# A change to a kernel

A Trainium2 kernel in raw Bass. Each change is traced through the code before it is run; then its result is given, and at the end why.

## The inputs

The reference program's inputs, by name, type and shape:

~~~text
x: float32 [4, 2048, 512]
ctx_768: float32 [4, 77, 384]
L0_xattn_W_text: float32 [512, 512]
L0_xattn_b_text: float32 [512]
L0_xattn_W_audio: float32 [384, 512]
L0_xattn_b_audio: float32 [512]
L0_xattn_W_out: float32 [512, 512]
L0_xattn_b_out: float32 [512]
L0_xattn_g1: float32 [512]
L0_xattn_beta1: float32 [512]
L0_xattn_g2: float32 [512]
L0_xattn_beta2: float32 [512]
L0_xattn_g_out: float32 [512]
L0_xattn_beta_out: float32 [512]
~~~

## The kernel

This version passes the check below. Parts that the changes do not touch are left out, as marked.

~~~python
from contextlib import ExitStack
import concourse.bass as bass
from concourse import mybir
F32 = mybir.dt.float32
F32R = mybir.dt.float32r
ALU = mybir.AluOpType
ACT = mybir.ActivationFunctionType
AX_X = mybir.AxisListType.X
P = 128
EPS = 1e-5
def cross_attention(nc, x, ctx, w_text, b_text, w_audio, b_audio, w_out, b_out,
                    g1, beta1, g2, beta2, g_out, beta_out, out):
    B, L, D = x.shape
    _, S, DA = ctx.shape
    H = w_text.shape[1]
    KD, KA, KH = D // P, DA // P, H // P
    SCALE = float(H) ** -0.5
    assert D == H == 4 * P and DA % P == 0 and S < P
    T = 2
    ROWS = T * P
    STEPS = B * L // ROWS
    PER_BATCH = L // ROWS
    BS = B * S
    KEYS = [(at, min(P, BS - at)) for at in range(0, BS, P)]
    SW = S + 3
    SC = S + 2
    NX = S + 1
    X_AT, X_ROW = 16, D + 96
    SC_AT = X_AT + D + 1
    HALF = SW + D // 2
# ... lines 31 to 35 left out
    LIN_A, ROOT_A, SCORE_A, NX_A = A_AT, A_AT + 1, A_AT + 2, A_AT + 2 + S
    KEPT = 1.0 - 2.0 ** -12
    with ExitStack() as stack:
        f32 = lambda ap: ap.bitcast(F32)
        def sb(name, shape, dt=F32):
            return stack.enter_context(nc.sbuf_tensor(name, shape, dt))
        def sem(name):
            return stack.enter_context(nc.semaphore(name))
        psT = stack.enter_context(nc.psum_tensor("psT", [P, 512], F32))
        psY = stack.enter_context(nc.psum_tensor("psY", [P, T, 1024], F32))
        psE = stack.enter_context(nc.psum_tensor("psE", [P, 512], F32))
        psO = stack.enter_context(nc.psum_tensor("psO", [P, 512], F32))
        psD = stack.enter_context(nc.psum_tensor("psD", [P, 512], F32))
        B_BANK = (psY[:, 0, 0:512], psY[:, 1, 0:512])
        A_BANK = (psY[:, 0, 512:1024], psY[:, 1, 512:1024])
        ident = sb("ident", [P, P])
        proj = sb("proj", [P, B, KD, ROW_W], F32R)
        wtT = sb("wtT", [P, 2, KH, D], F32R)
        wtT_hi, wtT_lo = wtT[:, 0], wtT[:, 1]
        score_c = sb("score_c", [P, B, SC])
        score_d = psD[:, 0:BS].rearrange("p (b s) -> p b s", b=B)
        floor = psD[:, BS:BS + 2 * T]
        gain = sb("gain", [P, H])
        shift = sb("shift", [P, H])
        neg_half = sb("neg_half", [P, 4])
        xs_rows = sb("xs", [P, B, T, X_ROW])
        xs = xs_rows[:, :, :, X_AT:X_AT + D]
        x_hi = sb("x_hi", [P, 2, T, D], F32R)
        x_lo = sb("x_lo", [P, 2, T, D], F32R)
# ... lines 65 to 71 stand in the diff
        neg_max = sb("neg_max", [P, B, T])
        S_A = P - S
        S_B = S - S_A
        prob = psD[:, BS + 2 * T:BS + 2 * T + T * S].rearrange("p (t s) -> p t s", t=T)
        parts = sb("parts", [P, T, 2 * S], F32R)
        prob_sum = sb("prob_sum", [P, B, T])
        mean_sum = sb("mean_sum", [P, 2, T])
        eps_sum = sb("eps_sum", [P, 2, T])
        inv_sum = sb("inv_sum", [P, B, T])
        parts_t = sb("parts_t", [P, 2, T, 2, P], F32R)
        hid = sb("hid", [P, 2, T, H])
        shift2 = sb("shift2", [P, B, T])
        zs = sb("zs", [P, B, T, H])
        waste_dve = sb("waste_dve", [P, 4, H + 32], mybir.dt.bfloat16)
        waste_act = sb("waste_act", [P, 2, H], mybir.dt.bfloat16)
# ... lines 87 to 90 left out
        bt_rows = sb("bt_rows", [P, H])
# ... lines 92 to 97 left out
        root = sb("root", [P, KD])
        root_cols = sb("root_cols", [P, KD], F32R)
# ... lines 100 to 103 left out
        sums = sb("sums", [P, 16])
# ... lines 105 to 108 left out
        vT = sb("vT", [P, KH, BS])
        vT_hi = sb("vT_hi", [P, KH, BS], F32R)
# ... lines 111 to 113 left out
        wo_hi = sb("wo_hi", [P, KH, H], F32R)
        wo_lo = sb("wo_lo", [P, KH, H], F32R)
        kvar = sb("kvar", [P, 4])
        krstd = sb("krstd", [P, 4])
# ... lines 118 to 130 left out
        kT = borrow(1, KH * BS).rearrange("p (k n) -> p k n", k=KH)
# ... lines 132 to 139 left out
        wo = xs_rows[:, 2:4, :, X_AT:X_AT + D].rearrange("p b t d -> p (b t) d")
# ... lines 141 to 146 left out
        root_rows = x_hi[:, 0]
# ... lines 148 to 150 left out
        wo_loaded = [sem(f"wo_loaded{n}") for n in range(2)]
        ctx_loaded, vec_loaded = sem("ctx_loaded"), sem("vec_loaded")
        bt_loaded, bo_loaded = sem("bt_loaded"), sem("bo_loaded")
# ... lines 154 to 159 left out
        vT_psum, vT_ready, vT_hi_ready, vT_lo_ready = sem("vT_psum"), sem("vT_ready"), sem("vT_hi_ready"), sem("vT_lo_ready")
        wc_ready, wtT_psum = sem("wc_ready"), sem("wtT_psum")
        wtT_hi_ready, wtT_lo_ready, lin_ready = sem("wtT_hi_ready"), sem("wtT_lo_ready"), sem("lin_ready")
        bc_ready, cd_cols_ready, pick_ready = sem("bc_ready"), sem("cd_cols_ready"), sem("pick_ready")
# ... lines 164 to 166 left out
        g_psum, g_hi, g_lo = sem("g_psum"), sem("g_hi"), sem("g_lo")
        mean_psum, kc_ready, ksq_ready, kvar_psum = sem("mean_psum"), sem("kc_ready"), sem("ksq_ready"), sem("kvar_psum")
        ksqsum_ready, diag_ready, krows_psum = sem("ksqsum_ready"), sem("diag_ready"), sem("krows_psum")
        kvar_ready, krstd_ready, kn_ready, kT_ready = sem("kvar_ready"), sem("krstd_ready"), sem("kn_ready"), sem("kT_ready")
        kg_hi_ready, kg_lo_ready = sem("kg_hi_ready"), sem("kg_lo_ready")
        wo_hi_ready, wo_ready = sem("wo_hi_ready"), sem("wo_ready")
# ... lines 173 to 177 left out
        gram_sq_ready, gram_dot_ready, kept_ready, left_ready, root_ready = sem("gram_sq_ready"), sem("gram_dot_ready"), sem("kept_ready"), sem("left_ready"), sem("root_ready")
        root_cols_ready, root_psum, root_rows_ready = sem("root_cols_ready"), sem("root_psum"), sem("root_rows_ready")
# ... lines 180 to 182 left out
        W_BANK = (psT[:], B_BANK[0], psD[:], psO[:])
        V_BANK = (A_BANK[0], A_BANK[1], B_BANK[1], psE[:])
        VAL_BANK = (psT[:], B_BANK[0], A_BANK[1])
        KSQ = (kSq0, A_BANK[1][:, 0:BS], B_BANK[1][:, 0:BS], psE[:, 0:BS])
# ... lines 187 to 193 stand in the diff
        xT_psum, x_hi_ready, x_lo_ready = sem("xT_psum"), sem("x_hi_ready"), sem("x_lo_ready")
        projB_psum, proj_psum = sem("projB_psum"), sem("proj_psum")
        part_ready, sc_ready, quad_ready = sem("part_ready"), sem("sc_ready"), sem("quad_ready")
        stat_ready = sem("stat_ready")
# ... lines 198 to 200 left out
        prob_ready = sem("prob_ready")
# ... lines 202 to 204 left out
        mix_psum, hid_ready, sq_ready = sem("mix_psum"), sem("hid_ready"), sem("sq_ready")
        shift2_ready = sem("shift2_ready")
        z_ready, zg_ready, out_ready = sem("z_ready"), sem("zg_ready"), sem("out_ready")
        LAST = STEPS - 1
# ... lines 209 to 215 stand in the diff
        PLACES = ((True, val_a, 0, 0, S), (True, val_a, S, 0, S_A), (True, val_b, 0, S_A, S), (False, val_b, S_B, 0, S))
        def segments(n):
            at, w = KEYS[n]
            for q in range(B):
                for high, dst, row, first, last in PLACES:
                    lo, hi = max(q * S + first, at), min(q * S + last, at + w)
                    if lo < hi:
                        yield high, dst, q, row + lo - q * S - first, lo - at, hi - lo
        SEGMENTS = [sum(1 for n in range(len(KEYS)) for seg in segments(n) if seg[2] == q) for q in range(B)]
        def written_out(body):
            for s in range(1, STEPS):
# ... lines 227 to 244 left out
        def _(sp):
# ... lines 246 to 266 left out
            def body(b, i, live):
# ... lines 268 to 292 left out
                if live(6):
                    q, j = (b - 6) % B, i + (b - 6) // B
                    wait_if_positive(sp, out_ready, T, i, T * (b - 6) + T)
                    dst = out[q, bass.ds(j * ROWS, ROWS), :].rearrange("(p t) d -> p t d", t=T)
# ... lines 297 to 306 left out
            def store(j, t, done, count):
                sp.wait_ge(done, count)
                dst = out[j % B, bass.ds(j // B * ROWS, ROWS), :].rearrange("(p t) d -> p t d", t=T)
# ... lines 310 to 322 left out
        def _(pool):
# ... lines 324 to 347 left out
            nc.gpsimd.memset(f32(root_rows), 0.0).then_inc(zeros_ready, 1)
# ... lines 349 to 352 left out
            nc.gpsimd.tensor_tensor(root[:], gram_left[:], half[:], ALU.pow).then_inc(root_ready, 1)
            def out_lo(k):
                pool.wait_ge(wo_hi_ready, k + 1)
                nc.gpsimd.tensor_tensor(wo_lo[:, k, :], wo[:, k, :], f32(wo_hi[:, k, :]), ALU.subtract).then_inc(wo_ready, 1)
            for k in range(KH):
                out_lo(k)
            def triangle(k):
                pool.wait_ge(pool_own, 5 + 2 * KD)
                pool.wait_ge(g_lo, k + 1)
# ... lines 362 to 373 stand in the diff
            nc.gpsimd.tensor_copy(proj[:, :, :, LIN_A], every_batch(lin[:])).then_inc(lin_hi_ready, 1)
            nc.gpsimd.tensor_copy(proj[:, :, :, ROOT_A], every_batch(f32(root_cols[:]))).then_inc(lin_lo_ready, 1)
            pool.wait_ge(lin_hi_ready, 1)
            nc.gpsimd.tensor_tensor(proj[:, :, :, LIN_B], every_batch(lin[:]), f32(proj[:, :, :, LIN_A]), ALU.subtract).then_inc(lin_lo_ready, 1)
            for k in range(KD):
                pool.wait_ge(turned_ready, k + 1)
                at = SW + k * P
                nc.gpsimd.tensor_tensor(proj[:, 0, k, at:at + P], f32(proj[:, 0, k, at:at + P]), f32(upper[:, k, :]), ALU.add).then_inc(gram_ready, 1)
            pool.wait_ge(gs_loaded, 32)
            nc.gpsimd.tensor_scalar(gain[:], gain[:], float(H) ** 0.5, 0.0, ALU.mult, ALU.add).then_inc(gain_ready, 1)
            pool.wait_ge(gain_ready, 1)
            def gain_of(b, i, t, lag):
                q = (b - lag) % B
                wait_if_positive(pool, z_ready, T, i, T * (b - lag) + t + 1)
                nc.gpsimd.tensor_tensor(zs[:, q, t, :], zs[:, q, t, :], gain[:], ALU.mult).then_inc(zg_ready, 1)
            def shift_of(b, i, t, lag):
                q = (b - lag) % B
                wait_if_positive(pool, zg_ready, T, i, T * (b - lag) + t + 1)
                nc.gpsimd.tensor_tensor(zs[:, q, t, :], zs[:, q, t, :], shift[:], ALU.add).then_inc(out_ready, 1)
            def body(b, i, live):
                if live(2) or live(4):
                    wait_if_positive(pool, stat_ready, 1, i, b - 1)
                    nc.gpsimd.tensor_tensor(rstd[:, b, :], stat_eps[:, b, :], neg_half[:], ALU.pow).then_inc(rstd_ready, 1)
                if live(4):
                    q = (b - 4) % B
                    wait_if_positive(pool, rstd_ready, 1, i, b - 1)
                    nc.gpsimd.tensor_tensor(shift2[:, q, :], sc[:, q, :, NX], rstd[:, b, T:2 * T], ALU.mult).then_inc(shift2_ready, 1)
# ... lines 401 to 404 left out
                    shift_of(b, i, 1, 5)
            written_out(body)
# ... lines 407 to 412 stand in the diff
            def late_gain(j, t):
                pool.wait_ge(z_ready, T * j + t + 1)
                nc.gpsimd.tensor_tensor(zs[:, j % B, t, :], zs[:, j % B, t, :], gain[:], ALU.mult).then_inc(zg_ready, 1)
            def late_shift(j, t):
                pool.wait_ge(zg_ready, T * j + t + 1)
                nc.gpsimd.tensor_tensor(zs[:, j % B, t, :], zs[:, j % B, t, :], shift[:], ALU.add).then_inc(out_ready, 1)
            inverse_root(STEPS - 1, (LAST + 1) % B, 0, 2 * T)
# ... lines 420 to 437 stand in the diff
                act.dma_start(vec_rows[n * KH:(n + 1) * KH, :], v.rearrange("(k p) -> k p", p=P)).then_inc(vec_loaded, 16)
            act.wait_ge(ones_ready, 1)
            nc.scalar.activation(waste_act[:, 0, 0:1], mean_of[:, 0:1], ACT.Exp).then_inc(act_own, 1)
            def load_row(row, v, loaded):
                act.dma_start(row[:], v.rearrange("(a h) -> a h", a=1).to_broadcast([P, H])).then_inc(loaded, 16)
            def text_sum(n, k):
                act.wait_ge(wt_loaded[k], 16)
                act.wait_ge(act_own, n + 1)
                nc.scalar.activation(waste_act[:, 0, :], wt[:, k, :], ACT.Copy, scale=-1.0 / H,
# ... lines 447 to 472 stand in the diff
                act.wait_ge(wtT_psum, k + 1)
                nc.scalar.activation(wtT_hi[:, k, :], W_BANK[k], ACT.Copy).then_inc(wtT_hi_ready, 1)
# ... lines 475 to 498 stand in the diff
                act.wait_ge(turned_psum, bank + 1)
                act.wait_ge(upper_ready, k + 1)
                nc.scalar.activation(proj[:, 0, k, SW:SW + (k + 1) * P], TURNED[k], ACT.Copy).then_inc(turned_ready, 1)
# ... lines 502 to 505 left out
            for k in range(KH):
                act.wait_ge(kn_ready, k + 1)
                nc.scalar.activation(kT[:, k, :], kT[:, k, :], ACT.Identity,
                                     bias=vec_cols[:, 2 * KH + k:2 * KH + k + 1]).then_inc(kT_ready, 1)
                if k >= 1:
                    act.wait_ge(kT_ready, k)
                    nc.scalar.activation(kg_hi[:, k - 1, :], kT[:, k - 1, :], ACT.Copy, scale=g1s[:, k - 1:k]).then_inc(kg_hi_ready, 1)
# ... lines 513 to 566 left out
            def parts_out(b, i):
                wait_if_positive(act, probT_psum, 1, i, b - 1)
                wait_if_positive(act, mix_psum, T, i, T * (b - 4) + T)
                nc.scalar.activation(parts_t[:, b % 2, :, :, :].rearrange("p t h r -> p (t h r)"), psE[:], ACT.Copy).then_inc(parts_t_ready, 1)
# ... lines 571 to 588 left out
            def params(where, row, freed, count, made):
                act.wait_ge(freed, count)
                nc.scalar.activation(where, row[:], ACT.Copy).then_inc(made, 1)
            written_out(body)
            END = STEPS // B
            def sum_weight(j, t):
                act.wait_ge(prob_ready, T * j + t + 1)
                nc.scalar.activation(weight(j, t), ident[:], ACT.Copy, scale=prob_sum[:, j % B, t:t + 1]).then_inc(weight_ready, 1)
            def last_exponential(t):
                act.wait_ge(max_ready, LAST + t + 1)
                act.wait_ge(prob_lo_ready, LAST + t)
                nc.scalar.activation(prob[:, t, :], logits[:, LAST % 2, t, :], ACT.Exp, bias=neg_max[:, LAST % B, t:t + 1],
                                     accum_out=prob_sum[:, LAST % B, t:t + 1]).then_inc(prob_ready, 1)
            def last_round(t):
                act.wait_ge(prob_ready, T * LAST + t + 1)
                act.wait_ge(probT_psum, LAST)
                nc.scalar.activation(parts[:, t, S_B:S_B + S], prob[:, t, :], ACT.Copy).then_inc(prob_hi_ready, 1)
            def last_parts_out(t):
                act.wait_ge(probT_psum, LAST + t + 1)
# ... lines 608 to 616 stand in the diff
            params(GAIN_P, gain, x_lo_ready, T * STEPS, gain_p_ready)
            normalise(0, END, 1, 5)
            square(0, END, 0)
            normalise(0, END, 0)
# ... lines 621 to 641 stand in the diff
        def _(dve):
            own = [0]
            def link(ins):
                own[0] += 1
                ins.then_inc(dve_own, 1)
                dve.wait_ge(dve_own, own[0])
            def centre_even(k):
                dve.wait_ge(wt_loaded[k], 16)
                link(nc.vector.reduce_sum(sums[:, 8 + k:9 + k], wt[:, k, :], axis=AX_X))
                link(nc.vector.tensor_scalar(sums[:, k:k + 1], sums[:, 8 + k:9 + k], -1.0 / H, None, ALU.mult))
                nc.vector.tensor_scalar(wt[:, k, :], wt[:, k, :], sums[:, k:k + 1], None, ALU.add).then_inc(wc_ready, 1)
            def centre_odd(n):
                k = 2 * n + 1
                dve.wait_ge(act_own, n + 2)
                nc.vector.tensor_scalar(wt[:, k, :], wt[:, k, :], sums[:, k:k + 1], None, ALU.add).then_inc(wc_ready, 1)
            def gram_dot(k):
# ... lines 658 to 675 stand in the diff
            dve.wait_ge(kept_ready, 1)
# ... lines 677 to 682 stand in the diff
                                               ALU.mult, ALU.subtract).then_inc(g_lo, 1)
            def linear(k):
                nc.vector.tensor_tensor_reduce(out=waste_dve[:, k, 0:H], in0=wt[:, k, :], in1=bt_rows[:], scale=2.0, scalar=0.0,
                                               op0=ALU.mult, op1=ALU.add, accum_out=lin[:, k:k + 1]).then_inc(lin_ready, 1)
            def keys_lo(k):
                dve.wait_ge(vT_hi_ready, k + 1)
                nc.vector.scalar_tensor_tensor(vT_lo[:, k, :], V_BANK[k][:, 0:BS], vec_cols[:, 3 * KH + k:3 * KH + k + 1],
                                               f32(vT_hi[:, k, :]), ALU.add, ALU.subtract).then_inc(vT_lo_ready, 1)
# ... lines 691 to 729 stand in the diff
            for n, (at, w) in enumerate(KEYS):
# ... lines 731 to 738 stand in the diff
            dve.wait_ge(cd_cols_ready, 2)
            nc.vector.tensor_copy(cd_parts[:, :, 0:2], cd_cols[:]).then_inc(cd_parts_ready, 1)
            dve.wait_ge(cd_parts_ready, 1)
            nc.vector.tensor_tensor(cd_parts[:, :, 2:4], cd_cols[:], f32(cd_parts[:, :, 0:2]), ALU.subtract).then_inc(cd_parts_ready, 1)
            def value(n):
                w = KEYS[n][1]
                dve.wait_ge(val_psum, n + 1)
                nc.vector.tensor_tensor_reduce(out=vbuf[0:w, n, :], in0=VAL_BANK[n][0:w, :], in1=bo_rows[0:w, :], scale=1.0, scalar=0.0,
                                               op0=ALU.add, op1=ALU.add, accum_out=vmean[0:w, 0, n:n + 1]).then_inc(val_ready, 1)
                dve.wait_ge(val_ready, n + 1)
                nc.vector.tensor_scalar(vmean[0:w, 1, n:n + 1], vmean[0:w, 0, n:n + 1], -1.0 / H, None, ALU.mult).then_inc(vmean_ready, 1)
# ... lines 750 to 757 left out
            for k in range(KH):
                nc.vector.scalar_tensor_tensor(kT[:, k, :], kT[:, k, :], vec_cols[:, KH + k:KH + k + 1], A_BANK[0][:, 0:BS],
                                               ALU.mult, ALU.mult).then_inc(kn_ready, 1)
            for k in range(KH):
                dve.wait_ge(kg_hi_ready, k + 1)
                nc.vector.scalar_tensor_tensor(kg_lo[:, k, :], kT[:, k, :], g1s[:, k:k + 1], f32(kg_hi[:, k, :]),
                                               ALU.mult, ALU.subtract).then_inc(kg_lo_ready, 1)
            def score_lo(k):
                dve.wait_ge(m_hi, k + 1)
                nc.vector.tensor_tensor(proj[:, :, k, SCORE_B:SCORE_B + S], M_BANK[k][:, 0:BS].rearrange("p (b s) -> p b s", b=B),
                                        f32(proj[:, :, k, SCORE_A:SCORE_A + S]), ALU.subtract).then_inc(m_lo, 1)
            def keys_rest(k):
                dve.wait_ge(kT_hi_ready, k + 1)
# ... lines 771 to 777 stand in the diff
                                        ident[0:4, n + 2:n + 3].to_broadcast([4, P]), ALU.add).then_inc(pick_ready, 1)
            value_lo(0)
# ... lines 780 to 785 left out
            nc.vector.tensor_tensor(cd_rows[0:4, 1, :], C_BANK[0:4, 0:BS], f32(cd_rows[0:4, 0, :]), ALU.subtract).then_inc(cd_rows_ready, 1)
# ... lines 787 to 791 left out
            nc.vector.tensor_copy(score_c[:, :, 1:1 + S], C_BANK[:, 0:BS].rearrange("p (b s) -> p b s", b=B)).then_inc(cd_ready, 1)
            nc.vector.tensor_tensor_reduce(out=waste_dve[:, 0, 0:H], in0=bt_rows[:], in1=bt_rows[:], scale=1.0, scalar=0.0,
# ... lines 794 to 800 stand in the diff
                wait_if_positive(dve, projB_psum, T, i, T * (b - 1) + t + 1)
                nc.vector.tensor_tensor(sc_part[:, t, :], psY[:, t, B_AT:B_AT + SC], score_c[:, q, :], ALU.add).then_inc(part_ready, 1)
            def scores_and_quad(b, i, t):
# ... lines 804 to 806 left out
                at = 512 + ROOT_A - HALF
                nc.vector.tensor_tensor(sc[:, q, t, :], psY[:, t, at:at + SC], sc_part[:, t, :], ALU.add).then_inc(sc_ready, 1)
                wait_if_positive(dve, sc_ready, T, i, T * (b - 1) + t + 1)
                nc.vector.tensor_tensor_reduce(out=waste_dve[:, t, 0:QUAD_W], in0=psY[:, t, QUAD_AT:QUAD_AT + QUAD_W],
                                               in1=xs_rows[:, q, t, X_AT - 1:X_AT - 1 + QUAD_W], scale=1.0, scalar=sums[:, 6:7],
                                               op0=ALU.mult, op1=ALU.add,
                                               accum_out=stat[:, (b + 1) % B, t:t + 1]).then_inc(quad_ready, 1)
# ... lines 814 to 875 left out
            END = STEPS // B
            def gained(j, t):
                q = j % B
                dve.wait_ge(gain_p_ready, 1)
                dve.wait_ge(hid_ready, T * j + t + 1)
                dve.wait_ge(out_stored[q], 16 * (PER_BATCH - 1))
                nc.vector.scalar_tensor_tensor(zs[:, q, t, :], hid[:, j % 2, t, :], sc[:, q, t, NX:NX + 1], GAIN_P,
                                               ALU.add, ALU.mult).then_inc(gained_ready, 1)
# ... lines 884 to 890 stand in the diff
            def scaled(j, t, roots, gains):
                q = j % B
                dve.wait_ge(shift_p_ready, 1)
                dve.wait_ge(rstd_ready, roots)
# ... lines 895 to 918 stand in the diff
                dve.wait_ge(sc_ready, T * LAST + t + 1)
                nc.vector.scalar_tensor_tensor(logits[:, LAST % 2, t, :], sc[:, q, t, 1:1 + S], rstd[:, r, t:t + 1], score_d[:, q, :],
                                               ALU.mult, ALU.add).then_inc(logits_ready, 1)
                dve.wait_ge(logits_ready, T * LAST + t + 1)
                nc.vector.reduce_max(neg_max[:, q, t:t + 1], logits[:, LAST % 2, t, :], axis=AX_X, negate=True).then_inc(max_ready, 1)
            def last_rest(t):
                dve.wait_ge(prob_hi_ready, LAST + t + 1)
                nc.vector.tensor_tensor(parts[:, t, S_B + S:2 * S], prob[:, t, 0:S_A], f32(parts[:, t, S_B:S_B + S_A]), ALU.subtract)
                nc.vector.tensor_tensor(parts[:, t, 0:S_B], prob[:, t, S_A:S], f32(parts[:, t, S_B + S_A:S_B + S]),
                                        ALU.subtract).then_inc(prob_lo_ready, 1)
            scores_and_quad(-1, END, 1)
            guard(0, END, lambda lag: True)
            residual(0, END, 0)
            shifted_logits(0, END)
# ... lines 933 to 962 stand in the diff
            scaled(LAST, 1, STEPS + 5, 6)
        @block.tensor
        def _(pe):
            def parts3(a_hi, a_lo, b_hi, b_lo):
                return (a_hi, b_hi), (a_hi, b_lo), (a_lo, b_hi)
            def keep_busy(count, bank):
                for n in range(count):
                    nc.tensor.matmul(bank[:, 0:P], mean_of, mean_of, start=True, stop=True)
            def text_transposes(j):
                pe.wait_ge(wc_ready, j + 1)
                for k in range(KH):
                    last = nc.tensor.transpose(W_BANK[k][:, j * P:(j + 1) * P], wt[:, j, k * P:(k + 1) * P], ident[:])
                    if j == KD - 1:
                        last.then_inc(wtT_psum, 1)
            def audio_product(j, k):
                pe.wait_ge(wa_loaded[j], 16)
                pe.wait_ge(cxT_ready, j + 1)
                last = nc.tensor.matmul(V_BANK[k][:, 0:BS], wa[:, j, k * P:(k + 1) * P], cxT[:, j, :],
                                        start=(j == 0), stop=(j == KA - 1))
                if j == KA - 1:
                    last.then_inc(vT_psum, 1)
# ... lines 984 to 987 left out
            for k in range(KA):
# ... lines 989 to 999 stand in the diff
            text_transposes(0)
            text_transposes(1)
            text_transposes(2)
            text_transposes(3)
# ... lines 1004 to 1037 stand in the diff
            def turn(j):
                pe.wait_ge(mask_ready, j + 1)
# ... lines 1040 to 1043 left out
            def values_product(n):
                at, keys = KEYS[n]
                passes = [(h, a, w) for h in range(KH) for a, w in parts3(vT_hi, vT_lo, wo_hi, wo_lo)]
                for m, (h, a, w) in enumerate(passes):
                    if n == 0 and m % 3 == 0:
                        pe.wait_ge(wo_ready, h + 1)
                    last = nc.tensor.matmul(VAL_BANK[n][0:keys, :], a[:, h, at:at + keys], w[:, h, :],
                                            start=(m == 0), stop=(m == len(passes) - 1))
                last.then_inc(val_psum, 1)
            def key_scales():
                pe.wait_ge(mean_r_ready, 2)
                pe.wait_ge(diag_ready, 2 * len(KEYS))
                for at, w in KEYS:
                    for n, d in enumerate((diag_hi, diag_lo)):
# ... lines 1058 to 1075 stand in the diff
                pe.wait_ge(x_loaded[b][t], 16 * (i + 1))
                wait_if_positive(pe, x_lo_ready, T, i, T * b + t)
                for k in range(KD):
                    last = nc.tensor.transpose(psT[:, k * P:(k + 1) * P], xs[:, b, t, k * P:(k + 1) * P], ident[:])
                last.then_inc(xT_psum, 1)
            def score_weights(k):
                passes = [(h, a, w) for h in range(KH) for a, w in parts3(wtT_hi, wtT_lo, kg_hi, kg_lo)]
                for n, (h, a, w) in enumerate(passes):
                    if k == 0 and n % 3 == 0:
                        pe.wait_ge(kg_lo_ready, h + 1)
                    last = nc.tensor.matmul(M_BANK[k][:, 0:BS], a[:, h, k * P:(k + 1) * P], w[:, h, :],
                                            start=(n == 0), stop=(n == len(passes) - 1))
# ... lines 1088 to 1177 left out
            END = STEPS // B
# ... lines 1179 to 1231 left out
~~~

## The check

Each version is built for the chip and then run in the instruction-level simulator with its race detector on. The run must end, and the outputs must be finite and agree with the reference within bounds. A version can fail by a data race, a semaphore race, a deadlock, NaN or inf, wrong values, a read of memory that it has not written, or a refusal by the build. The simulator fills memory that was never written with NaN and refuses most reads of bytes that still belong to an earlier tile. The race detector takes semaphore waits and drains, with what follows from them, as order. Queue order serves between TensorE's matmuls and transposes, except in the row-tile case below; on another engine it does not order a compute instruction's write after an earlier compute instruction's read, whatever the distance. It also counts as data races, when nothing orders them, two engines on one PSUM bank and 32-partition quadrant, reads included; two matmuls from different row tiles of one tiling mode into one bank and quadrant; and two Pool instructions in which different Q7 cores both read or both write the same 16 partitions, the cores being counted from each operand's start partition. A wait on an engine's compute instruction covers its earlier compute instructions. Most reads of SBUF or PSUM bytes last written under another tensor's name are refused, padding included.

## Change 1, to the kernel above

~~~diff
--- before.py
+++ after.py
@@ -65,7 +65,6 @@
         sc = xs_rows[:, :, :, SC_AT:SC_AT + SC]
         sc_part = sb("sc_part", [P, T, SC])
         stat = sb("stat", [P, B, 2 * T])
-        floor_end = sb("floor_end", [P, 2 * T])
         stat_eps = sb("stat_eps", [P, B, 2 * T])
         rstd = sb("rstd", [P, B, 2 * T])
         logits = sb("logits", [P, 2, T, S])
@@ -187,7 +186,7 @@
         M_BANK = (psO[:], A_BANK[0], B_BANK[0], A_BANK[1])
         C_BANK, D_BANK = psE[:], psD[:]
         TURNED = (B_BANK[1][:, 0:P], B_BANK[1][:, P:3 * P], psE[:, 0:3 * P], psD[:])
-        ROOT_BANK = A_BANK[1]
+        ROOT_BANK = psD[:]
         CTX_BANK, VEC_BANK = (psT[:], B_BANK[0], psD[:]), psO[:]
         x_loaded = [[sem(f"x_loaded{b}{t}") for t in range(T)] for b in range(B)]
         out_stored = [sem(f"out_stored{b}") for b in range(B)]
@@ -209,7 +208,7 @@
         GAIN_P, SHIFT_P = psT[:], B_BANK[0]
         SUM_P = {(LAST - 1, 0): psO[:], (LAST - 1, 1): A_BANK[0], (LAST, 0): A_BANK[1], (LAST, 1): B_BANK[1]}
         gain_p_ready, shift_p_ready, gained_ready, out_tail = sem("gain_p_ready"), sem("shift_p_ready"), sem("gained_ready"), sem("out_tail")
-        weight_ready, sums_ready = sem("weight_ready"), sem("sums_ready")
+        weight_ready, sums_ready, eps_ready = sem("weight_ready"), sem("sums_ready"), sem("eps_ready")
         def weight(j, t):
             n = T * (j - LAST + 1) + t
             return bt_rows[:, n * P:(n + 1) * P]
@@ -362,12 +361,12 @@
                 nc.gpsimd.tensor_tensor(rest[k][:, 0:P], f32(rest[k][:, 0:P]), mask[:], ALU.mult).then_inc(mask_ready, 1)
                 at = SW + k * P
                 nc.gpsimd.tensor_tensor(upper[:, k, :], f32(proj[:, 0, k, at:at + P]), mask[:], ALU.mult).then_inc(upper_ready, 1)
+            pool.wait_ge(kvar_ready, 1)
+            nc.gpsimd.tensor_tensor(krstd[:, 0:3], kvar[:, 0:3], neg_half[:, 0:3], ALU.pow).then_inc(krstd_ready, 1)
             triangle(0)
             triangle(1)
             triangle(2)
             triangle(3)
-            pool.wait_ge(kvar_ready, 1)
-            nc.gpsimd.tensor_tensor(krstd[:, 0:3], kvar[:, 0:3], neg_half[:, 0:3], ALU.pow).then_inc(krstd_ready, 1)
             def every_batch(cols):
                 return cols.rearrange("p (a k) -> p a k", a=1).to_broadcast([P, B, KD])
             pool.wait_ge(lin_ready, KD)
@@ -407,6 +406,20 @@
             def inverse_root(n, q, at, w):
                 pool.wait_ge(stat_ready, n)
                 nc.gpsimd.tensor_tensor(rstd[:, q, at:at + w], stat_eps[:, q, at:at + w], neg_half[:, 0:w], ALU.pow).then_inc(rstd_ready, 1)
+            def guarded(n, at, w, what, count):
+                q = (LAST + 2) % B
+                pool.wait_ge(what, count)
+                nc.gpsimd.tensor_scalar(stat_eps[:, q, at:at + w], stat[:, q, at:at + w], 0.0, H * EPS, ALU.max, ALU.add).then_inc(stat_ready, 1)
+                inverse_root(n, q, at, w)
+            def guarded_sum(n, j, t, w):
+                pool.wait_ge(sq_ready, T * j + t + w)
+                pool.wait_ge(eps_ready, j - LAST + 2)
+                nc.gpsimd.tensor_tensor(stat_eps[:, j % B, T + t:T + t + w], stat[:, j % B, T + t:T + t + w],
+                                        eps_sum[:, j - LAST + 1, t:t + w], ALU.add).then_inc(stat_ready, 1)
+                inverse_root(n, j % B, T + t, w)
+            def mean_of_sum(j):
+                pool.wait_ge(prob_ready, T * j + T)
+                nc.gpsimd.tensor_tensor(mean_sum[:, j - LAST + 1, :], sc[:, j % B, :, NX], prob_sum[:, j % B, :], ALU.mult).then_inc(sums_ready, 1)
             def mean_shift(n, j):
                 pool.wait_ge(rstd_ready, n)
                 nc.gpsimd.tensor_tensor(shift2[:, j % B, :], sc[:, j % B, :, NX], rstd[:, j % B, T:2 * T], ALU.mult).then_inc(shift2_ready, 1)
@@ -420,18 +433,20 @@
             mean_shift(STEPS - 1, LAST - 3)
             late_gain(LAST - 4, 0)
             late_gain(LAST - 4, 1)
-            inverse_root(STEPS, (LAST + 2) % B, 0, 1)
+            guarded(STEPS, 0, 1, quad_ready, T * LAST + 1)
+            mean_of_sum(LAST - 1)
             late_shift(LAST - 4, 0)
-            inverse_root(STEPS + 1, (LAST + 2) % B, 1, 1)
+            guarded(STEPS + 1, 1, 1, quad_ready, T * STEPS)
             late_shift(LAST - 4, 1)
-            inverse_root(STEPS + 2, (LAST + 2) % B, T, T)
+            guarded(STEPS + 2, T, T, sq_ready, T * (LAST - 2) + T)
             late_gain(LAST - 3, 0)
-            inverse_root(STEPS + 3, (LAST - 1) % B, T, T)
+            mean_of_sum(LAST)
             late_gain(LAST - 3, 1)
-            inverse_root(STEPS + 4, LAST % B, T, 1)
+            guarded_sum(STEPS + 3, LAST - 1, 0, T)
             late_shift(LAST - 3, 0)
-            inverse_root(STEPS + 5, LAST % B, T + 1, 1)
+            guarded_sum(STEPS + 4, LAST, 0, 1)
             late_shift(LAST - 3, 1)
+            guarded_sum(STEPS + 5, LAST, 1, 1)
         @block.scalar
         def _(act):
             for n, v in enumerate(VECS):
@@ -447,26 +462,25 @@
                                      accum_out=sums[:, k:k + 1]).then_inc(act_own, 1)
             def audio(k):
                 act.wait_ge(vT_psum, k + 1)
-                for dst, made in ((vT, vT_ready), (vT_hi, vT_hi_ready)):
+                for dst, made in ((vT_hi, vT_hi_ready), (vT, vT_ready)):
                     nc.scalar.activation(dst[:, k, :], V_BANK[k][:, 0:BS], ACT.Identity,
                                          bias=vec_cols[:, 3 * KH + k:3 * KH + k + 1]).then_inc(made, 1)
             nc.scalar.activation(mean_r, mean_of, ACT.Copy).then_inc(mean_r_ready, 1)
             act.wait_ge(ones_ready, 2)
             nc.scalar.activation(ones_r, ones, ACT.Copy).then_inc(mean_r_ready, 1)
-            def out_hi(n):
-                act.wait_ge(wo_loaded[n], 16)
-                for k in (2 * n, 2 * n + 1):
-                    nc.scalar.activation(wo_hi[:, k, :], wo[:, k, :], ACT.Copy).then_inc(wo_hi_ready, 1)
+            def out_hi(k):
+                act.wait_ge(wo_loaded[k // 2], 16)
+                nc.scalar.activation(wo_hi[:, k, :], wo[:, k, :], ACT.Copy).then_inc(wo_hi_ready, 1)
             for k in range(KA):
                 act.wait_ge(cxT_psum, k + 1)
                 nc.scalar.activation(cxT[:, k, :], CTX_BANK[k][:, 0:BS], ACT.Copy).then_inc(cxT_ready, 1)
             text_sum(0, 1)
+            load_row(bt_rows, b_text, bt_loaded)
             def gram_square(k):
                 act.wait_ge(wc_ready, k + 1)
                 nc.scalar.activation(waste_act[:, 1, :], wt[:, k, :], ACT.Square, accum_out=gram_diag[:, k:k + 1]).then_inc(gram_sq_ready, 1)
             gram_square(0)
             text_sum(1, 3)
-            load_row(bt_rows, b_text, bt_loaded)
             act.wait_ge(vec_ready, 1)
             audio(0)
             for k in range(KH):
@@ -475,24 +489,32 @@
             def t_hi(k):
                 act.wait_ge(g_psum, k + 1)
                 nc.scalar.activation(proj[:, 0, k, SW + k * P:SW + D], W_BANK[k][:, 0:D - k * P], ACT.Copy, scale=2.0).then_inc(g_hi, 1)
-            out_hi(0)
+            def root_row(n, scale):
+                nc.scalar.activation(root_rows[0:1, n, :], ROOT_BANK[0:1, :], ACT.Copy, scale=scale).then_inc(root_rows_ready, 1)
+            def key_square(k):
+                act.wait_ge(kc_ready, k + 1)
+                act.wait_ge(vT_lo_ready, KH)
+                nc.scalar.activation(KSQ[k], kT[:, k, :], ACT.Square).then_inc(ksq_ready, 1)
             audio(1)
             audio(2)
             audio(3)
-            out_hi(1)
+            out_hi(0)
             act.wait_ge(root_psum, 1)
             act.wait_ge(zeros_ready, 4)
-            nc.scalar.activation(root_rows[0:1, 1, :], ROOT_BANK[0:1, :], ACT.Copy, scale=-1.0).then_inc(root_rows_ready, 1)
-            nc.scalar.activation(root_rows[0:1, 0, :], ROOT_BANK[0:1, :], ACT.Copy).then_inc(root_rows_ready, 1)
+            root_row(1, -1.0)
+            root_row(0, 1.0)
+            out_hi(1)
             t_hi(0)
+            key_square(0)
+            key_square(1)
+            key_square(2)
+            key_square(3)
+            out_hi(2)
+            out_hi(3)
+            t_hi(1)
             load_row(bo_rows, b_out, bo_loaded)
-            t_hi(1)
-            for k in range(KH):
-                act.wait_ge(kc_ready, k + 1)
-                act.wait_ge(vT_hi_ready, KH)
-                nc.scalar.activation(KSQ[k], kT[:, k, :], ACT.Square).then_inc(ksq_ready, 1)
-            for k in range(2, KD):
-                t_hi(k)
+            t_hi(2)
+            t_hi(3)
             load_row(gain, g_out, gs_loaded)
             load_row(shift, beta_out, gs_loaded)
             for k, bank in enumerate((0, 0, 1, 2)):
@@ -608,9 +630,12 @@
                 act.wait_ge(mix_psum, T * (LAST - 1))
                 nc.scalar.activation(parts_t[:, LAST % 2, t, :, :].rearrange("p h r -> p (h r)"),
                                      psE[:, 2 * t * P:2 * (t + 1) * P], ACT.Copy).then_inc(parts_t_ready, 1)
+            def sum_eps(j):
+                act.wait_ge(prob_ready, T * j + T)
+                nc.scalar.activation(eps_sum[:, j - LAST + 1, :], prob_sum[:, j % B, :], ACT.Square, scale=(H * EPS) ** 0.5).then_inc(eps_ready, 1)
             def sum_square(j, t):
                 act.wait_ge(mix_psum, T * j + t + 1)
-                act.wait_ge(sums_ready, 2 * (j - LAST + 1) + 1)
+                act.wait_ge(sums_ready, j - LAST + 2)
                 act.wait_ge(sq_ready, T * (j - 1) + t + 1)
                 nc.scalar.activation(waste_act[:, t, :], SUM_P[j, t], ACT.Square, bias=mean_sum[:, j - LAST + 1, t:t + 1],
                                      accum_out=stat[:, j % B, T + t:T + t + 1]).then_inc(sq_ready, 1)
@@ -621,21 +646,23 @@
             exponentials(0, END)
             prob_round(0, END)
             sum_weight(LAST - 1, 0)
+            parts_out(0, END)
             normalise(0, END, 1)
-            parts_out(0, END)
             last_exponential(0)
             last_round(0)
             sum_weight(LAST - 1, 1)
             square(0, END, 1)
-            params(SHIFT_P, shift, quad_ready, T * LAST + 1, shift_p_ready)
-            sum_square(LAST - 1, 0)
+            sum_eps(LAST - 1)
             last_parts_out(0)
             sum_weight(LAST, 0)
+            sum_square(LAST - 1, 0)
             last_exponential(1)
             last_round(1)
+            params(SHIFT_P, shift, quad_ready, T * LAST + 1, shift_p_ready)
             sum_square(LAST - 1, 1)
             last_parts_out(1)
             sum_weight(LAST, 1)
+            sum_eps(LAST)
             sum_square(LAST, 0)
             sum_square(LAST, 1)
         @block.vector
@@ -658,18 +685,15 @@
                 dve.wait_ge(wc_ready, k + 1)
                 nc.vector.tensor_tensor_reduce(out=waste_dve[:, k, 0:H], in0=wt[:, k, :], in1=wt[:, k, :], scale=1.0, scalar=0.0,
                                                op0=ALU.mult, op1=ALU.add, accum_out=gram_diag[:, k:k + 1]).then_inc(gram_dot_ready, 1)
+            centre_even(0)
             dve.wait_ge(vec_psum, 1)
             nc.vector.tensor_copy(vec_cols[:], VEC_BANK[:, 0:len(VECS) * KH]).then_inc(vec_ready, 1)
-            centre_even(0)
             centre_odd(0)
             centre_even(2)
             centre_odd(1)
             gram_dot(1)
             gram_dot(2)
             gram_dot(3)
-            for k in range(KH):
-                dve.wait_ge(wtT_hi_ready, k + 1)
-                nc.vector.tensor_tensor(wtT_lo[:, k, :], W_BANK[k], f32(wtT_hi[:, k, :]), ALU.subtract).then_inc(wtT_lo_ready, 1)
             dve.wait_ge(gram_sq_ready, 1)
             dve.wait_ge(gram_dot_ready, 3)
             nc.vector.tensor_scalar(gram_kept[:], gram_diag[:], KEPT, None, ALU.mult).then_inc(kept_ready, 1)
@@ -677,6 +701,19 @@
             nc.vector.tensor_tensor(gram_left[:], gram_diag[:], f32(gram_kept[:]), ALU.subtract).then_inc(left_ready, 1)
             dve.wait_ge(left_ready, 1)
             nc.vector.tensor_scalar(gram_left[:], gram_left[:], 1e-30, None, ALU.max).then_inc(left_ready, 1)
+            dve.wait_ge(bt_loaded, 16)
+            link(nc.vector.reduce_sum(sums[:, 4:5], bt_rows[:], axis=AX_X))
+            link(nc.vector.tensor_scalar(sums[:, 5:6], sums[:, 4:5], -1.0 / H, None, ALU.mult))
+            nc.vector.tensor_scalar(bt_rows[:], bt_rows[:], sums[:, 5:6], None, ALU.add).then_inc(bc_ready, 1)
+            def text_lo(k):
+                dve.wait_ge(wtT_hi_ready, k + 1)
+                nc.vector.tensor_tensor(wtT_lo[:, k, :], W_BANK[k], f32(wtT_hi[:, k, :]), ALU.subtract).then_inc(wtT_lo_ready, 1)
+            text_lo(0)
+            dve.wait_ge(root_ready, 1)
+            nc.vector.tensor_copy(root_cols[:], root[:]).then_inc(root_cols_ready, 1)
+            text_lo(1)
+            text_lo(2)
+            text_lo(3)
             def t_lo(k):
                 dve.wait_ge(g_hi, k + 1)
                 nc.vector.scalar_tensor_tensor(rest[k], W_BANK[k][:, 0:D - k * P], 2.0, f32(proj[:, 0, k, SW + k * P:SW + D]),
@@ -691,39 +728,33 @@
             dve.wait_ge(vec_ready, 1)
             keys_lo(0)
             keys_lo(1)
-            dve.wait_ge(root_ready, 1)
-            nc.vector.tensor_copy(root_cols[:], root[:]).then_inc(root_cols_ready, 1)
             keys_lo(2)
             keys_lo(3)
-            dve.wait_ge(bt_loaded, 16)
-            link(nc.vector.reduce_sum(sums[:, 4:5], bt_rows[:], axis=AX_X))
-            link(nc.vector.tensor_scalar(sums[:, 5:6], sums[:, 4:5], -1.0 / H, None, ALU.mult))
-            nc.vector.tensor_scalar(bt_rows[:], bt_rows[:], sums[:, 5:6], None, ALU.add).then_inc(bc_ready, 1)
+            dve.wait_ge(bc_ready, 1)
+            dve.wait_ge(wc_ready, KD)
+            linear(0)
             def lo_part(b, i, t):
                 wait_if_positive(dve, x_hi_ready, T, i, T * b + t + 1)
                 nc.vector.tensor_tensor(x_lo[:, b % 2, t, :], psT[:], f32(x_hi[:, b % 2, t, :]),
                                         ALU.subtract).then_inc(x_lo_ready, 1)
             dve.wait_ge(mean_psum, 1)
+            dve.wait_ge(vT_ready, KH)
             for k in range(KH):
                 nc.vector.tensor_tensor(kT[:, k, :], vT[:, k, :], A_BANK[0][:, 0:BS], ALU.subtract).then_inc(kc_ready, 1)
             t_lo(0)
-            t_lo(1)
-            dve.wait_ge(bc_ready, 1)
-            dve.wait_ge(wc_ready, KD)
-            linear(0)
             for k in range(1, KH):
                 dve.wait_ge(ksq_ready, k + 1)
                 if k > 1:
                     dve.wait_ge(ksqsum_ready, k - 1)
                 nc.vector.tensor_tensor(kSqLive, kSq0 if k == 1 else kSqLive, KSQ[k], ALU.add).then_inc(ksqsum_ready, 1)
+            t_lo(1)
             link(nc.vector.memset(kvar[:], 1.0))
-            for k in range(2, KD):
-                t_lo(k)
             dve.wait_ge(kvar_psum, 1)
             for n, (at, w) in enumerate(KEYS):
                 last = nc.vector.tensor_scalar(kvar[0:w, n:n + 1], A_BANK[1][0:w, n:n + 1], EPS, None, ALU.add)
             last.then_inc(kvar_ready, 1)
-            linear(1)
+            t_lo(2)
+            t_lo(3)
             dve.wait_ge(krstd_ready, 1)
             for n, (at, w) in enumerate(KEYS):
                 nc.vector.tensor_scalar(diag_hi[:, at:at + w], ident[:, 0:w], krstd[:, n:n + 1], None, ALU.mult).then_inc(diag_ready, 1)
@@ -731,8 +762,7 @@
                 dve.wait_ge(diag_ready, n + 1)
                 nc.vector.scalar_tensor_tensor(diag_lo[:, at:at + w], ident[:, 0:w], krstd[:, n:n + 1],
                                                f32(diag_hi[:, at:at + w]), ALU.mult, ALU.subtract).then_inc(diag_ready, 1)
-            linear(2)
-            linear(KD - 1)
+            linear(1)
             dve.wait_ge(vec_ready, 1)
             nc.vector.scalar_tensor_tensor(cd_cols[:, :, 0], vec_cols[:, 5 * KH:6 * KH], sums[:, 5:6], g1s, ALU.add, ALU.mult).then_inc(cd_cols_ready, 1)
             nc.vector.tensor_scalar(cd_cols[:, :, 1], vec_cols[:, 4 * KH:5 * KH], SCALE, None, ALU.mult).then_inc(cd_cols_ready, 1)
@@ -771,7 +801,9 @@
                 nc.vector.tensor_tensor(kT_lo[:, k, :], kT[:, k, :], f32(kT_hi[:, k, :]), ALU.subtract).then_inc(kT_lo_ready, 1)
             lo_part(0, 0, 0)
             value(1)
+            linear(2)
             value(2)
+            linear(KD - 1)
             dve.wait_ge(zeros_ready, 4)
             for n in range(2):
                 nc.vector.tensor_tensor(pick[0:4, n, :], ident[0:4, n:n + 1].to_broadcast([4, P]),
@@ -794,7 +826,6 @@
                                            op0=ALU.mult, op1=ALU.add, accum_out=sums[:, 6:7]).then_inc(dve_own, 1)
             own[0] += 1
             link(nc.vector.memset(floor, H * EPS))
-            link(nc.vector.memset(floor_end[:], H * EPS))
             dve.wait_ge(cd_ready, 1)
             def part_of_scores(b, i, t):
                 q = (b - 1) % B
@@ -884,7 +915,7 @@
             def gained_sum(j, t):
                 q = j % B
                 dve.wait_ge(sq_ready, T * j + t + 1)
-                dve.wait_ge(sums_ready, 2 * (j - LAST + 1) + 1)
+                dve.wait_ge(sums_ready, j - LAST + 2)
                 dve.wait_ge(out_stored[q], 16 * (PER_BATCH - 1))
                 nc.vector.scalar_tensor_tensor(zs[:, q, t, :], SUM_P[j, t], mean_sum[:, j - LAST + 1, t:t + 1], gain[:],
                                                ALU.add, ALU.mult).then_inc(gained_ready, 1)
@@ -895,24 +926,6 @@
                 dve.wait_ge(gained_ready, gains)
                 nc.vector.scalar_tensor_tensor(zs[:, q, t, :], zs[:, q, t, :], rstd[:, q, T + t:T + t + 1], SHIFT_P,
                                                ALU.mult, ALU.add).then_inc(out_tail, 1)
-            def score_guard(at, w, quads):
-                q = (LAST + 2) % B
-                dve.wait_ge(quad_ready, quads)
-                if at + w > T:
-                    dve.wait_ge(sq_ready, T * (LAST - 1))
-                nc.vector.scalar_tensor_tensor(stat_eps[:, q, at:at + w], stat[:, q, at:at + w], H * EPS, floor_end[:, 0:w],
-                                               ALU.add, ALU.max).then_inc(stat_ready, 1)
-            def sum_guard(j, t, w):
-                dve.wait_ge(sq_ready, T * j + t + w)
-                dve.wait_ge(sums_ready, 2 * (j - LAST + 1) + 2)
-                nc.vector.tensor_tensor(stat_eps[:, j % B, T + t:T + t + w], stat[:, j % B, T + t:T + t + w],
-                                        eps_sum[:, j - LAST + 1, t:t + w], ALU.add).then_inc(stat_ready, 1)
-            def sums_of(j):
-                q, n = j % B, j - LAST + 1
-                dve.wait_ge(prob_ready, T * j + T)
-                nc.vector.tensor_tensor(mean_sum[:, n, :], sc[:, q, :, NX], prob_sum[:, q, :], ALU.mult).then_inc(sums_ready, 1)
-                nc.vector.scalar_tensor_tensor(eps_sum[:, n, :], prob_sum[:, q, :], H * EPS, prob_sum[:, q, :],
-                                               ALU.mult, ALU.mult).then_inc(sums_ready, 1)
             def last_logits(t):
                 q, r = LAST % B, (LAST + 2) % B
                 dve.wait_ge(rstd_ready, STEPS + t)
@@ -933,30 +946,22 @@
             part_of_scores(0, END, 0)
             largest(0, END)
             scores_and_quad(0, END, 0)
-            score_guard(0, 1, T * LAST + 1)
             prob_rest(0, END)
             part_of_scores(0, END, 1)
             residual(0, END, 1)
             last_logits(0)
             scores_and_quad(0, END, 1)
-            score_guard(1, 1, T * STEPS)
             last_rest(0)
-            sums_of(LAST - 1)
+            gained(LAST - 2, 0)
             last_logits(1)
-            score_guard(T, T, T * STEPS)
-            gained(LAST - 2, 0)
             gained(LAST - 2, 1)
             last_rest(1)
-            sums_of(LAST)
             scaled(LAST - 2, 0, STEPS + 2, 1)
-            sum_guard(LAST - 1, 0, T)
+            gained_sum(LAST - 1, 0)
             scaled(LAST - 2, 1, STEPS + 2, 2)
-            gained_sum(LAST - 1, 0)
-            sum_guard(LAST, 0, 1)
             gained_sum(LAST - 1, 1)
+            gained_sum(LAST, 0)
             scaled(LAST - 1, 0, STEPS + 3, 3)
-            sum_guard(LAST, 1, 1)
-            gained_sum(LAST, 0)
             scaled(LAST - 1, 1, STEPS + 3, 4)
             gained_sum(LAST, 1)
             scaled(LAST, 0, STEPS + 4, 5)
@@ -989,11 +994,12 @@
                 for b in range(B):
                     last = nc.tensor.transpose(CTX_BANK[k][:, b * S:(b + 1) * S], cx[:, b, k * P:(k + 1) * P], ident[0:S, 0:S])
                 last.then_inc(cxT_psum, 1)
+            for k in range(KH):
+                audio_product(0, k)
             pe.wait_ge(vec_loaded, 16 * len(VECS))
             nc.tensor.transpose(VEC_BANK[:, 0:len(VECS) * KH], vec_rows[:], ident[0:len(VECS) * KH, 0:len(VECS) * KH]).then_inc(vec_psum, 1)
-            for j in range(2):
-                for k in range(KH):
-                    audio_product(j, k)
+            for k in range(KH):
+                audio_product(1, k)
             audio_product(2, 0)
             pe.wait_ge(vec_ready, 1)
             pe.wait_ge(cxT_ready, KA)
@@ -1004,34 +1010,35 @@
             audio_product(2, 1)
             audio_product(2, 2)
             audio_product(2, 3)
-            def gram(k):
-                passes = [(h, a, w) for h in range(KH) for a, w in parts3(wtT_hi, wtT_lo, wtT_hi, wtT_lo)]
+            def gram(k, rows=range(KH)):
+                passes = [(h, a, w) for h in rows for a, w in parts3(wtT_hi, wtT_lo, wtT_hi, wtT_lo)]
                 for n, (h, a, w) in enumerate(passes):
                     if k == 0 and n % 3 == 0:
                         pe.wait_ge(wtT_lo_ready, h + 1)
                     nc.tensor.matmul(W_BANK[k][:, 0:D - k * P], a[:, h, k * P:(k + 1) * P], w[:, h, k * P:D],
-                                     start=(n == 0), stop=False)
+                                     start=(h == 0 and n == 0), stop=False)
             def less_root(k):
                 pe.wait_ge(root_rows_ready, 2)
                 nc.tensor.matmul(W_BANK[k][:, 0:D - k * P], root_rows[:, 0, k * P:(k + 1) * P], root_rows[:, 1, k * P:D],
                                  start=False, stop=True).then_inc(g_psum, 1)
             gram(0)
-            gram(1)
-            gram(2)
             pe.wait_ge(root_cols_ready, 1)
-            pe.wait_ge(vT_lo_ready, 2)
             for k in range(KD):
                 last = nc.tensor.transpose(ROOT_BANK[0:1, k * P:(k + 1) * P], f32(root_cols[:, k:k + 1]), ident[:])
             last.then_inc(root_psum, 1)
+            gram(1, range(0, 2))
             pe.wait_ge(mean_r_ready, 1)
             pe.wait_ge(vT_hi_ready, KH)
+            pe.wait_ge(vT_ready, 1)
             pe.wait_ge(vT_lo_ready, KH)
             passes = [(k, v) for v in (vT_hi, vT_lo) for k in range(KH)]
             for n, (k, v) in enumerate(passes):
                 last = nc.tensor.matmul(A_BANK[0][:, 0:BS], mean_r, v[:, k, :], start=(n == 0), stop=(n == len(passes) - 1))
             last.then_inc(mean_psum, 1)
             less_root(0)
+            gram(1, range(2, KH))
             less_root(1)
+            gram(2)
             less_root(2)
             gram(3)
             less_root(3)
@@ -1058,18 +1065,18 @@
                         last = nc.tensor.matmul(A_BANK[0][:, at:at + w], ones_r, d[:, at:at + w], start=(n == 0), stop=(n == 1))
                 last.then_inc(krows_psum, 1)
             pe.wait_ge(ones_ready, 2)
-            pe.wait_ge(g_lo, 1)
-            values_product(0)
             pe.wait_ge(ksqsum_ready, KH - 1)
             pe.wait_ge(zeros_ready, 1)
             for n, (at, w) in enumerate(KEYS):
                 last = nc.tensor.matmul(A_BANK[1][:, n:n + 1], kSqSum[:, at:at + P], mean_of[:, 0:1], start=True, stop=True)
             last.then_inc(kvar_psum, 1)
+            pe.wait_ge(g_lo, 1)
+            values_product(0)
+            key_scales()
             pe.wait_ge(g_lo, 2)
             values_product(1)
             for j in range(KD):
                 turn(j)
-            key_scales()
             pe.wait_ge(kvar_ready, 1)
             values_product(2)
             def transpose_x(b, i, t):
~~~

### Trace

1. Hunks in order.
- `floor_end` is removed, with its memset.
- `ROOT_BANK` moves from `A_BANK[1]` to `psD[:]`, which is also `W_BANK[2]` and `CTX_BANK[2]`.
- New semaphore `eps_ready`.
- Pool: `krstd` pow moves before `triangle(0..3)`.
- Pool tail: `guarded`, `guarded_sum`, `mean_of_sum` take over `stat_eps`, `mean_sum`, `stat_ready`, `sums_ready`.
- ACT `audio`: `vT_hi` is written before `vT`. `out_hi` goes per k. `bt_rows` loads earlier.
- ACT: `root_row`; `key_square` waits on `vT_lo_ready` KH; `t_hi` and `out_hi` are reordered.
- ACT tail: `sum_eps` writes `eps_sum`; the `sums_ready` counts change; reorder.
- DVE prologue: `centre_even(0)`, `bt_rows` centring, `text_lo`, `root_cols`, `linear`, `t_lo` move; new wait on `vT_ready` KH.
- DVE tail: guards removed; reorder.
- PE: audio products, split `gram(1)`, root transposes, `kvar` matmuls and `key_scales` move; new wait on `vT_ready` 1.

2. The swap in `audio(k)`. ACT now runs, per k:
- first `activation(vT_hi[:, k, :], V_BANK[k][:, 0:BS])`, then `vT_hi_ready` += 1;
- second `activation(vT[:, k, :], V_BANK[k][:, 0:BS])`, then `vT_ready` += 1.

DVE `keys_lo(k)` is unchanged: `dve.wait_ge(vT_hi_ready, k + 1)`, then it reads `V_BANK[k][:, 0:BS]`. Before the change the `vT_hi` write was ACT's last read of `V_BANK[k]`, so this wait covered both reads. Now it covers only the first.

3. Does another wait order `keys_lo(k)` after the second ACT read? The DVE waits ahead of `keys_lo(0)` are `vec_psum`, `wt_loaded`, `act_own`, `gram_sq_ready`, `bt_loaded`, `wtT_hi_ready` 1..4, `root_ready`, `vec_ready`.
- k=0: ACT's order is `audio(0)`, then the `wtT_hi` loop. `text_lo(3)` waits `wtT_hi_ready >= 4`, an ACT instruction later than both reads of `A_BANK[0]`. Covered.
- k=1: `keys_lo(1)` waits `vT_hi_ready >= 2`, met by the first activation of `audio(1)`. The second activation reads `A_BANK[1]` and raises `vT_ready` to 2. No DVE wait so far names an ACT instruction at or after it. The preceding DVE instruction `keys_lo(0)` adds no order with ACT. In the other direction, ACT's second read waits only on `vT_psum`.
- k=2: `vT_hi_ready >= 3` covers `audio(1)` in full but only the first read of `B_BANK[1]`.
- k=3: the same holds for `psE`.
- `dve.wait_ge(vT_ready, KH)` stands after `keys_lo(3)` and `linear(0)`, before the `kT` subtraction. It is too late for these reads.

So for k = 1, 2, 3 ACT and DVE read the same bank on all 128 partitions with nothing ordering them. The Trainium skill, PSUM — Partial Sum Buffer, states that two engines on one bank and quadrant collide even when both only read, and the check counts this as a data race. Finding: a PSUM bank conflict on `A_BANK[1]`, first at `keys_lo(1)`.

4. `ROOT_BANK = psD`. The root transposes write `psD[0:1, :]` after `gram(0)`. The prior readers of `W_BANK[2]` are ACT's `wtT_hi` copy and DVE `text_lo(2)`. `gram(0)` waits `wtT_lo_ready` up to 4 at h=3, and `text_lo(3)` waited `wtT_hi_ready >= 4`, so both are ordered. `gram(2)` later overwrites psD. It follows `less_root(0)`, which waits `root_rows_ready >= 2`, so both ACT reads are finished. The dropped `vT_lo_ready >= 2` protected `A_BANK[1]`, which the transposes no longer touch.

5. Split `gram(1)`. The first call has `rows` 0..1 and `start` true at h=0, n=0. The second call begins at h=2, n=0, so `start` is false and it accumulates. Between them PE writes `A_BANK[0]` and `psT`. `B_BANK[0]` is `psY[:, 0, 0:512]` and `A_BANK[0]` is columns 512..1023, a different 2 KiB bank, so the written bits of `W_BANK[1]` survive. The sum holds all 12 passes.

6. Mean matmul into `A_BANK[0]` = `V_BANK[0]`. Its readers are both ACT activations of `audio(0)` and `keys_lo(0)`. The waits on `vT_ready >= 1` and `vT_lo_ready >= KH` close both.

7. `key_square(k)` writes `KSQ[1..3]` into `A_BANK[1]`, `B_BANK[1]`, `psE`. DVE's reads are closed by `vT_lo_ready >= KH`. ACT's own earlier reads are closed through `kc_ready`, since DVE waited `vT_ready >= KH` before raising it.

8. Prologue deadlock? PE `gram(0)` needs `text_lo(1..3)`, which now sit behind `root_ready`. Pool's pow needs `gram_left`, written on DVE earlier; the Pool lines before it are left out. ACT `t_hi(0)` needs `g_psum` 1, which needs ACT's root rows (earlier), and the mean matmul needs `keys_lo(3)`. DVE `t_lo(0)` precedes the `ksqsum` loop, ACT `key_square` needs only `kc_ready`. `t_lo(1)` needs `t_hi(1)`, after `out_hi(3)`, which needs only a DMA. `kvar_psum` needs `ksqsum_ready >= 3`, reached before `t_lo(1)`. Pool `krstd` follows `out_lo(3)` and `kvar_ready`. DVE `t_lo(2)`, `t_lo(3)` then `diag`; PE `key_scales` follows. `turn(j)` needs `triangle(j)`, which needs `g_lo`. No cycle in the printed lines.

9. `key_scales` writes `A_BANK[0]`, last read by the DVE `kT` subtraction, and `diag_ready` comes from later DVE instructions. The `kvar` matmuls write `A_BANK[1]`, read as `KSQ[1]` by the first `ksqsum` add, covered by `ksqsum_ready >= 3`.

10. `linear(2)` and `linear(3)` move later and still read `wt` and `bt_rows`. Where `wt` is placed and who reuses its bytes is left out. Pool waits `lin_ready >= KD` before `gram_ready`. `value(1)` and `value(2)` precede those calls and need `val_psum`, whose PE waits are `g_lo`, `diag_ready`, `mask_ready`, `kvar_ready`, none behind `lin_ready`.

11. Tail counts. `sums_ready` now rises once per `mean_of_sum`: j=LAST-1 gives 1, j=LAST gives 2, matching `j - LAST + 2`. `eps_ready` follows the same count. `stat_ready` increments come from Pool in the order STEPS..STEPS+5 and each `inverse_root(n)` waits on the preceding one. `max(stat, 0) + H*EPS` equals `max(stat + H*EPS, H*EPS)`. `Square` with scale `(H*EPS)**0.5` gives `H*EPS*prob_sum²`. All new Pool operands are in SBUF. The DVE `guard` and its count of `stat_ready` are left out. Pool's `mean_of_sum(LAST)` needs the second `last_exponential`, which needs `last_logits(1)` and `rstd_ready` STEPS+1, raised earlier on Pool. `gained(LAST - 2, 0)` needs `hid_ready`, whose producer is left out. These come long after the prologue.

12. Weighing. Steps 4 to 11 close or rest on omitted lines. Step 3 leaves an unordered pair on every schedule: ACT's `vT` activation and DVE's `keys_lo(k)` on `V_BANK[k]` for k = 1, 2, 3. It lies early in the prologue, ahead of any tail fault. The forecast is a data race, reported on `A_BANK[1]` at `audio(1)` against `keys_lo(1)`.

Verdict before the run: it fails with a data race (chance of passing: 5 in 100).

### Result

The version failed with a data race.

~~~text
PsumBankConflict: PSUM bank conflict (core 0): DVE READ(psY) and the earlier Activation READ(psY) both use PSUM bank 4, partitions 0-31, and nothing orders them: the earlier instruction is Activation instruction #24 and engine DVE is only synchronized with Activation instructions through #23.
Prior Instruction I-766 : ACT Activation out=[dt.float32@vT_set+308:[[1232, 128], [1, 308]]] in=[dt.float32@psY_set+1536:[[2048, 128], [1, 308]], dt.float32@vec_cols_set+13:[[24, 128], [1, 1]], 1, 0] func=ActivationFunctionType.Identity  update:S[vT_ready]++1
Current Instruction I-1780 : DVE TensorScalarPtr wait:S[vT_hi_ready]>=2 out=[dt.float32r@vT_lo_set+308:[[1232, 128], [1, 308]]] in=[dt.float32@psY_set+1536:[[2048, 128], [1, 308]], dt.float32@vec_cols_set+13:[[24, 128], [1, 1]], dt.float32@vT_hi_set+308:[[1232, 128], [1, 308]]] op0=AluOpType.add reverse0=False op1=AluOpType.subtract reverse1=False apply_transpose=False is_tensor_scalar_addr=False is_scalar_tensor_tensor=True is_tensor_tensor_scan=False negate_second_output=False  update:S[vT_lo_ready]++1
~~~

## Trying a fix

Step 3 found this: Activation #24 (I-766, raising `vT_ready`) and DVE I-1780, waiting `vT_hi_ready>=2`, both read `A_BANK[1]`, reported as bank 4. `keys_lo(k)` must wait for the swapped loop's second read, `vT_ready >= k + 1`; this covers k = 2, 3 and keeps the swap.

~~~diff
--- before.py
+++ after.py
@@ -723,5 +723,5 @@
                                                op0=ALU.mult, op1=ALU.add, accum_out=lin[:, k:k + 1]).then_inc(lin_ready, 1)
             def keys_lo(k):
-                dve.wait_ge(vT_hi_ready, k + 1)
+                dve.wait_ge(vT_ready, k + 1)
                 nc.vector.scalar_tensor_tensor(vT_lo[:, k, :], V_BANK[k][:, 0:BS], vec_cols[:, 3 * KH + k:3 * KH + k + 1],
                                                f32(vT_hi[:, k, :]), ALU.add, ALU.subtract).then_inc(vT_lo_ready, 1)
~~~

The `vT` activation follows the `vT_hi` activation on ACT, so a wait for `vT_ready >= k + 1` orders both bank reads and the `vT_hi` write before `keys_lo(k)`. ACT needs nothing from `keys_lo(k)` to finish `audio(k)`, so no cycle arises and no count or space changes. The remaining risk is a later fault that this one hid, in the later `linear` calls or the Pool tail, where left-out lines matter. A pass is more likely than not. Chance of passing: 69 in 100.

The patched version passed the check.

The run confirms the cause and the patch in the simulator; the patched version was not run on a chip. Waiting on `vT_ready >= k + 1` cures the fault for every k and keeps the swapped order. The later DVE wait for `vT_ready` at `KH` now adds no order. PE's wait for `vT_ready` at 1 added none before the patch either, since PE's wait for `vT_hi_ready` at `KH` already covers `audio(0)` in full. No second place needed mending.

## Why change 1 failed

The deciding rule comes from the check and from the Trainium skill, "PSUM — Partial Sum Buffer": two engines may not access one bank and quadrant at once, even when both only read. In the passing kernel the `vT_hi` write was the last read of the bank in `audio(k)`, so a wait on it covered both. A chip would be harmed when the reads overlap: that page reports a collision error and mostly wrong data for colliding readers.

The trace in hindsight. Step 3 decided it. One clause of step 8 is false: `key_square` does not need only `kc_ready`, since it also waits on `vT_lo_ready` `KH`, as steps 1 and 7 say. DVE raises that count in `keys_lo`, ahead of `kc_ready`, so the finding of no cycle stands. Step 10 is wrong that `value(1)` and `value(2)` both precede the two `linear` calls: `value(2)` comes after `linear(2)` and precedes only `linear(KD - 1)`. Its list of PE waits also leaves out some, such as `ksqsum_ready` and `wo_ready`, but DVE and Pool raise these two ahead of `linear(2)` and of the wait for `lin_ready`, so they make no cycle. Step 3's list of DVE waits leaves out some on DVE's own counts, such as `wc_ready` and `left_ready`, which name no ACT instruction. Step 2's "last read" holds only within `audio(k)`, since before the change ACT's root rows read `A_BANK[1]` later; its point about the wait stands.

Steps 8, 10 and 11 rested partly on left-out lines: the Pool lines before the `root` pow, the placement of `wt`, the DVE `guard` and the producer of `hid_ready`. The patched version differs from the failing one only in the wait of `keys_lo`, so it keeps all of these, and those doubts close for the check. The conflicts predicted for k = 2 and 3 are the same fault, not reached in the failing run; the new wait covers them too.

To carry over. When two instructions of one engine that access the same PSUM bank and quadrant are reordered, check that every later access there by another engine is ordered after the one that now comes last, for instance by its own semaphore, by a wait on a later compute instruction of that engine, or through the waits of another engine. Run the check for each loop index, since an unrelated wait on a later instruction of that engine may cover only the first trip.
